# Issuing queue of the final output stores: from the sync engine to the scalar engine

A Trainium2 kernel in raw Bass, reviewed for correctness before it was run.

## The reference

~~~python
import numpy as np
import jax
import jax.numpy as jnp
def _softmax(x, axis=-1):
    return jax.nn.softmax(x, axis=axis)
def _gelu(x):
    return jax.nn.gelu(x, approximate=True)
def _silu(x):
    return jax.nn.silu(x)
def _sigmoid(x):
    return jax.nn.sigmoid(x)
def _layernorm(x, axis=-1, eps=1e-05):
    m = jnp.mean(x, axis=axis, keepdims=True)
    v = jnp.var(x, axis=axis, keepdims=True)
    return (x - m) / jnp.sqrt(v + eps)
def _scatter_add(tgt, idx, src, axis=0):
    return tgt.at[idx].add(src)
def _segment_sum(src, seg, n):
    return jax.ops.segment_sum(src, seg, n)
kernel_name = 'mk_flamingo_gated_d1_seqx_r8_5054a7'
def setup_inputs(seed: int=0):
    np.random.seed(seed)
    _w = jnp.asarray
    def _rec_inputs():
        import jax
        import jax.numpy as jnp
        _rk = jax.random.key(seed)
        x = 7.22e-05 + 1 * jax.random.normal(jax.random.fold_in(_rk, 1), (8, 128, 512), jnp.float32)
        _lenS = 128 - jax.random.randint(jax.random.fold_in(_rk, 7), (8,), 0, max(1, 128 // 4) + 1, jnp.int32)
        _lenS2 = 128 - jax.random.randint(jax.random.fold_in(_rk, 8), (8,), 0, max(1, 128 // 4) + 1, jnp.int32)
        _ctx_4096P = jax.random.normal(jax.random.fold_in(_rk, 11), (8, 16, 512), jnp.float32)
        _ctx_4096c = jax.random.dirichlet(jax.random.fold_in(_rk, 511), 0.3 * jnp.ones((16,), jnp.float32), (8, 128))
        _ctx_4096t = jnp.einsum('bsk,bkd->bsd', _ctx_4096c, _ctx_4096P)
        _ctx_4096t = _ctx_4096t * jax.lax.rsqrt(jnp.mean(jnp.square(_ctx_4096t)) + 1e-12) * 0.953939
        ctx_4096 = 4.13588e-05 + 0.999923 * (_ctx_4096t + 0.3 * jax.random.normal(jax.random.fold_in(_rk, 611), (8, 128, 512), jnp.float32))
        _validS = jnp.arange(128)[None, :] < _lenS[:, None]
        _validS2 = jnp.arange(128)[None, :] < _lenS2[:, None]
        _causal = jnp.tril(jnp.ones((128, 128), dtype=bool))
        mask_BxSxS2_bk0 = jnp.logical_not(jnp.broadcast_to(_validS2[:, None, :], (8, 128, 128)))
        _g = jax.random.normal(jax.random.fold_in(_rk, 9001), (2, 1), jnp.float32)
        _g = jnp.sign(_g) * jnp.maximum(jnp.abs(_g), 1.0) + (_g == 0) * 1.0
        g_xattn = _g[0]
        g_ffn = _g[1]
        return (x, ctx_4096, mask_BxSxS2_bk0, g_xattn, g_ffn)
    x, ctx_4096, mask_BxSxS2_bk0, g_xattn, g_ffn = _rec_inputs()
    def _L0_xattn_setup():
        import jax, jax.numpy as jnp
        import numpy as np
        B, LQ, LK, D, H, DH = (2, 128, 128, 512, 32, 128)
        EPS = 1e-05
        def _rmsnorm(x, weight):
            var = jnp.mean(jnp.square(x), axis=-1, keepdims=True)
            return x * jax.lax.rsqrt(var + EPS) * weight
        key = jax.random.key(seed)
        ks = jax.random.split(key, 8)
        scale = 0.02
        return {'hidden_states': jax.random.normal(ks[0], (B, LQ, D), jnp.float32), 'key_value_states': jax.random.normal(ks[1], (B, LK, D), jnp.float32), 'attention_mask': jax.random.randint(ks[2], (B, LQ, LK), 0, 2) > 0, 'position_bias': jax.random.normal(ks[3], (H, LQ, LK), jnp.float32), 'ln_weight': jnp.ones((D,), jnp.float32), 'w_q': jax.random.normal(ks[4], (H * DH, D), jnp.float32) * scale, 'w_k': jax.random.normal(ks[5], (H * DH, D), jnp.float32) * scale, 'w_v': jax.random.normal(ks[6], (H * DH, D), jnp.float32) * scale, 'w_out': jax.random.normal(ks[7], (D, H * DH), jnp.float32) * scale}
    _L0_xattn_all = _L0_xattn_setup()
    _L0_xattn_in = {k: v for k, v in _L0_xattn_all.items() if k in ('position_bias', 'ln_weight', 'w_q', 'w_k', 'w_v', 'w_out')}
    del _L0_xattn_all
    def _L0_ffn_setup():
        import jax, jax.numpy as jnp
        import numpy as np
        DIM = 512
        INTER = 128
        E = 16
        GROUPS = 4
        LIM = 2
        K = 2
        SHARED_INTER = 2 * INTER
        SCALE = 1.0
        key = jax.random.key(seed)
        ks = jax.random.split(key, 16)
        def n(k, shape, s=0.02):
            return jax.random.normal(k, shape, jnp.float32) * s
        return {'x': jax.random.normal(ks[0], (1, 256, DIM), jnp.float32), 'router_w': n(ks[1], (DIM, E)), 'router_b': n(ks[2], (E,)), 'router_bias': n(ks[3], (E,), 1.0), 'ew1': n(ks[4], (E, DIM, INTER)), 'eb1': n(ks[5], (E, INTER)), 'ew2': n(ks[6], (E, DIM, INTER)), 'eb2': n(ks[7], (E, INTER)), 'ew3': n(ks[8], (E, INTER, DIM)), 'eb3': n(ks[9], (E, DIM)), 'sw1': n(ks[10], (DIM, SHARED_INTER)), 'sb1': n(ks[11], (SHARED_INTER,)), 'sw2': n(ks[12], (DIM, SHARED_INTER)), 'sb2': n(ks[13], (SHARED_INTER,)), 'sw3': n(ks[14], (SHARED_INTER, DIM)), 'sb3': n(ks[15], (DIM,))}
    _L0_ffn_all = _L0_ffn_setup()
    _L0_ffn_in = {k: v for k, v in _L0_ffn_all.items() if k in ('router_w', 'router_b', 'router_bias', 'ew1', 'eb1', 'ew2', 'eb2', 'ew3', 'eb3', 'sw1', 'sb1', 'sw2', 'sb2', 'sw3', 'sb3')}
    del _L0_ffn_all
    return {'x': x, 'ctx_4096': ctx_4096, 'mask_BxSxS2_bk0': mask_BxSxS2_bk0, 'g_xattn': g_xattn, 'g_ffn': g_ffn, 'L0_xattn_position_bias': _L0_xattn_in['position_bias'], 'L0_xattn_ln_weight': _L0_xattn_in['ln_weight'], 'L0_xattn_w_q': _L0_xattn_in['w_q'], 'L0_xattn_w_k': _L0_xattn_in['w_k'], 'L0_xattn_w_v': _L0_xattn_in['w_v'], 'L0_xattn_w_out': _L0_xattn_in['w_out'], 'L0_ffn_router_w': _L0_ffn_in['router_w'], 'L0_ffn_router_b': _L0_ffn_in['router_b'], 'L0_ffn_router_bias': _L0_ffn_in['router_bias'], 'L0_ffn_ew1': _L0_ffn_in['ew1'], 'L0_ffn_eb1': _L0_ffn_in['eb1'], 'L0_ffn_ew2': _L0_ffn_in['ew2'], 'L0_ffn_eb2': _L0_ffn_in['eb2'], 'L0_ffn_ew3': _L0_ffn_in['ew3'], 'L0_ffn_eb3': _L0_ffn_in['eb3'], 'L0_ffn_sw1': _L0_ffn_in['sw1'], 'L0_ffn_sb1': _L0_ffn_in['sb1'], 'L0_ffn_sw2': _L0_ffn_in['sw2'], 'L0_ffn_sb2': _L0_ffn_in['sb2'], 'L0_ffn_sw3': _L0_ffn_in['sw3'], 'L0_ffn_sb3': _L0_ffn_in['sb3']}
def reference(x, ctx_4096, mask_BxSxS2_bk0, g_xattn, g_ffn, L0_xattn_position_bias, L0_xattn_ln_weight, L0_xattn_w_q, L0_xattn_w_k, L0_xattn_w_v, L0_xattn_w_out, L0_ffn_router_w, L0_ffn_router_b, L0_ffn_router_bias, L0_ffn_ew1, L0_ffn_eb1, L0_ffn_ew2, L0_ffn_eb2, L0_ffn_ew3, L0_ffn_eb3, L0_ffn_sw1, L0_ffn_sb1, L0_ffn_sw2, L0_ffn_sb2, L0_ffn_sw3, L0_ffn_sb3):
    import jax
    import jax.numpy as jnp
    def _L0_xattn_ref(hidden_states, key_value_states, attention_mask, position_bias, ln_weight, w_q, w_k, w_v, w_out):
        import jax, jax.numpy as jnp
        import numpy as np
        B, LQ, LK, D, H, DH = (2, 128, 128, 512, 32, 128)
        EPS = 1e-05
        def _rmsnorm(x, weight):
            var = jnp.mean(jnp.square(x), axis=-1, keepdims=True)
            return x * jax.lax.rsqrt(var + EPS) * weight
        x = _rmsnorm(hidden_states, ln_weight)
        b, lq, _ = x.shape
        lk = key_value_states.shape[1]
        h_q = (x @ w_q.T).reshape(b, lq, H, DH)
        h_k = (key_value_states @ w_k.T).reshape(b, lk, H, DH)
        h_v = (key_value_states @ w_v.T).reshape(b, lk, H, DH)
        score = jnp.einsum('bqhd,bkhd->bhqk', h_q, h_k)
        score = score + position_bias[None]
        m = attention_mask[:, None]
        score = jnp.where(m, score, -jnp.inf)
        score = jax.nn.softmax(score, axis=-1)
        score = jnp.where(m, score, 0.0)
        attn = jnp.einsum('bhqk,bkhd->bqhd', score, h_v).reshape(b, lq, H * DH)
        out = attn @ w_out.T
        return hidden_states + out
    def _L0_ffn_ref(x, router_w, router_b, router_bias, ew1, eb1, ew2, eb2, ew3, eb3, sw1, sb1, sw2, sb2, sw3, sb3):
        import jax, jax.numpy as jnp
        import numpy as np
        DIM = 512
        INTER = 128
        E = 16
        GROUPS = 4
        LIM = 2
        K = 2
        SHARED_INTER = 2 * INTER
        SCALE = 1.0
        shape = x.shape
        xt = x.reshape(-1, DIM)
        T = xt.shape[0]
        logits = xt @ router_w + router_b
        scores = jax.nn.softmax(logits.astype(jnp.float32), axis=-1) + router_bias
        g = scores.reshape(T, GROUPS, E // GROUPS)
        _, gidx = jax.lax.top_k(g.max(axis=-1), LIM)
        keep = jnp.zeros((T, GROUPS), bool).at[jnp.arange(T)[:, None], gidx].set(True)
        masked = jnp.where(keep[:, :, None], g, -jnp.inf).reshape(T, E)
        _, idx = jax.lax.top_k(masked, K)
        vals = (jnp.take_along_axis(scores, idx, axis=1) * SCALE).astype(x.dtype)
        gate = jnp.zeros((T, E), x.dtype).at[jnp.arange(T)[:, None], idx].add(vals)
        def step(y, p):
            w1, b1, w2, b2, w3, b3, ge = p
            h = jax.nn.silu(xt @ w1 + b1) * (xt @ w2 + b2)
            return (y + ge[:, None] * (h @ w3 + b3), None)
        y, _ = jax.lax.scan(step, jnp.zeros_like(xt), (ew1, eb1, ew2, eb2, ew3, eb3, gate.T))
        z = jax.nn.silu(xt @ sw1 + sb1) * (xt @ sw2 + sb2) @ sw3 + sb3
        return (y + z).reshape(shape)
    x = x + jnp.tanh(g_xattn[0]) * _L0_xattn_ref(_layernorm(x, axis=-1), ctx_4096, mask_BxSxS2_bk0, L0_xattn_position_bias, L0_xattn_ln_weight, L0_xattn_w_q, L0_xattn_w_k, L0_xattn_w_v, L0_xattn_w_out)
    x = x + jnp.tanh(g_ffn[0]) * _L0_ffn_ref(_layernorm(x, axis=-1), L0_ffn_router_w, L0_ffn_router_b, L0_ffn_router_bias, L0_ffn_ew1, L0_ffn_eb1, L0_ffn_ew2, L0_ffn_eb2, L0_ffn_ew3, L0_ffn_eb3, L0_ffn_sw1, L0_ffn_sb1, L0_ffn_sw2, L0_ffn_sb2, L0_ffn_sw3, L0_ffn_sb3)
    return x
_drawn_inputs = setup_inputs
def setup_inputs(seed=0):
    import zlib
    import numpy as np
    out = dict(_drawn_inputs(seed))
    spreads = {'L0_xattn_ln_weight': (1.0, 0.537)}
    factors = {'L0_ffn_router_w': 25.632,
     'L0_ffn_router_b': 200.0,
     'L0_ffn_eb1': 37.328,
     'L0_ffn_eb2': 37.029,
     'L0_ffn_sw1': 3.157,
     'L0_ffn_sb1': 8.0,
     'L0_ffn_sw2': 3.073,
     'L0_ffn_sb2': 8.0,
     'L0_ffn_sw3': 3.085,
     'L0_ffn_sb3': 5.416}
    for name, (base, spread) in spreads.items():
        noise = np.random.default_rng([zlib.crc32(name.encode()), seed]).standard_normal(out[name].shape)
        drawn = base * np.exp(spread * noise) if base else spread * noise
        out[name] = jnp.asarray(drawn.astype(out[name].dtype))
    for name, factor in factors.items():
        out[name] = (out[name] * factor).astype(out[name].dtype)
    return out
~~~

## The kernel before

This version passed the check below.

Parts that the change does not touch are left out, as marked.

~~~python
from contextlib import ExitStack
import concourse.bass as bass
from concourse import mybir
F32 = mybir.dt.float32
F32R = mybir.dt.float32r
I32 = mybir.dt.int32
U8 = mybir.dt.uint8
ALU = mybir.AluOpType
ACT = mybir.ActivationFunctionType
AX = mybir.AxisListType
P = 128
B = 8
D = 512
C = D // P
T = B * P
H = 32
G = 4
NG = H // G
HALF = T // 2
BH = B // 2
E = 16
EG = 4
EM = E // EG
SH = 2
TOP = 2
NB = (TOP * T + E * (P - 1)) // P
NS = NB + 1
XB = 11
assert NS == H
GP = 32
W12 = 2 * C * P
EPS = 1e-5
BIG = 1e30
# ... lines 34 to 36 left out
def build(nc, x, ctxT, mask, gains, pbias, lnw, wqk, wv, wo, sw12, sw3, ew12, eb12, ew3, rw, rb, b3, out):
    with ExitStack() as stack:
# ... lines 39 to 65 left out
        xT_lo = place("xT_lo", [P, C, T], F32R, at_xT + C * T * 4)
        acc = place("acc", [P, B, D], F32)
        at_wo = room(2 * G * D * 4)
        wo_hi = place("wo_hi", [P, G, D], F32R, at_wo)
# ... lines 70 to 106 left out
        token_no = place("token_no", [P, B], F32)
        slot_at = place("slot_at", [P, TOP * B], I32)
        base_i = place("base_i", [P, TOP * B], I32)
        ones = place("ones", [P, P], F32)
        before = place("before", [P, P], F32)
# ... lines 112 to 144 left out
        at_w12 = [at_qk + n * (2 * W12 + 8) * 4 for n in range(SH)]
        block_hot = place("block_hot", [P, TOP * B, NS], F32, at_w12[0])
        token_part = place("token_part", [P, TOP * B, NS], F32R, at_w12[0] + TOP * B * NS * 4)
        assert 2 * TOP * B * NS <= 2 * W12
        row_hot = place("row_hot", [P, TOP * B, P], F32R, at_w12[1])
        assert TOP * B * P * 4 <= 2 * W12 * 4
        cursor = [at_w12[0]]
        def several(name, cols, count=2):
# ... lines 153 to 159 left out
        DX = D + E
        xb = [place("xb0", [P, DX], F32, cursor[0])]
        assert cursor[0] + DX * 4 <= at_w12[1] + 2 * W12 * 4
        XB_FIRST = 1 + 2 * T * 4 // (DX * 4)
# ... lines 164 to 189 left out
        first_slot = small("first_slot", [P, E])
        slot_f = small("slot_f", [P, TOP * B])
        slot_i = small("slot_i", [P, TOP * B], I32)
        block_i, row_i = small("block_i", [P, TOP * B], I32), small("row_i", [P, TOP * B], I32)
        block_f, row_f = small("block_f", [P, TOP * B]), small("row_f", [P, TOP * B])
        block_no_i = small("block_no_i", [1, NS], I32)
        block_no = small("block_no", [1, NS])
# ... lines 197 to 209 left out
        def bank(name):
            return stack.enter_context(nc.psum_tensor(name, [P, D], F32))
# ... lines 212 to 222 left out
        x_rows = nc.dram_tensor("x_rows", (T, DX), F32, kind="Internal").ap()
        y_slots = nc.dram_tensor("y_slots", (NS * P, D), F32, kind="Internal").ap()
        x_row_blocks = x_rows.rearrange("(b p) d -> b p d", p=P)
        y_slot_blocks = y_slots.rearrange("(b p) d -> b p d", p=P)
        def sem(name):
            return stack.enter_context(nc.semaphore(name))
# ... lines 229 to 236 left out
        ew12_in, ew3_in = sem("ew12_in"), sem("ew3_in")
        xb_in = [sem(f"xb_in{n}") for n in range(XB)]
        bias_in, x_rows_in, cleared = sem("bias_in"), sem("x_rows_in"), sem("cleared")
        y_stored = [sem("y_stored0"), sem("y_stored1")]
        y_pick_in = [sem(f"y_pick_in{t}") for t in range(B)]
        ctx_hi_done, ctx_split = sem("ctx_hi_done"), sem("ctx_split")
        wqk_hi_done, wqk_split = sem("wqk_hi_done"), sem("wqk_split")
        wv_hi_done, wv_split = sem("wv_hi_done"), sem("wv_split")
        wo_hi_done, wo_split = sem("wo_hi_done"), sem("wo_split")
        w12_hi_done, w12_split = sem("w12_hi_done"), sem("w12_split")
        w3_hi_done, w3_split = sem("w3_hi_done"), sem("w3_split")
        rw_split = sem("rw_split")
        x_normed, residual_added, shift_ready, logits_copied, logitsT_psum = map(
            sem, ("x_normed", "residual_added", "shift_ready", "logits_copied", "logitsT_psum"))
        ident_done, mask_done, gain_done = sem("ident_done"), sem("mask_done"), sem("gain_done")
        rank_done, rms_ready, ln_ready = map(sem, ("rank_done", "rms_ready", "ln_ready"))
        var_ready, rstd_ready, half_done = sem("var_ready"), sem("rstd_ready"), sem("half_done")
        xn_ready, xT_psum, xT_hi_done, xT_split = map(sem, ("xn_ready", "xT_psum", "xT_hi_done", "xT_split"))
        qk_psum, qk_sbuf, v_psum, v_sbuf = map(sem, ("qk_psum", "qk_sbuf", "v_psum", "v_sbuf"))
        o_psum, o_added = sem("o_psum"), sem("o_added")
        bias_ready, score_psum, score_biased, max_done, exp_done = map(
            sem, ("bias_ready", "score_psum", "score_biased", "max_done", "exp_done"))
        row_scaled = sem("row_scaled")
        probs_ready, pT_psum, pT_sbuf, attn_psum, attn_hi_done, attn_split = map(
            sem, ("probs_ready", "pT_psum", "pT_sbuf", "attn_psum", "attn_hi_done", "attn_split"))
        logits_psum, logits_read, router_in, router_exp, gates_done = map(
            sem, ("logits_psum", "logits_read", "router_in", "router_exp", "gates_done"))
        h_psum, silu_done, h_gated, h_hi_done, h_split = map(
            sem, ("h_psum", "silu_done", "h_gated", "h_hi_done", "h_split"))
        gT_psum, gT_sbuf, shared_psum, shared_added = map(
            sem, ("gT_psum", "gT_sbuf", "shared_psum", "shared_added"))
        const_done, counts_ready, rank_psum, slots_ready, owner_ready = map(
            sem, ("const_done", "counts_ready", "rank_psum", "slots_ready", "owner_ready"))
        tokens_hot, token_psum, token_ready, gates_out_ready, gates_known = map(
            sem, ("tokens_hot", "token_psum", "token_ready", "gates_out_ready", "gates_known"))
        h2_done = sem("h2_done")
        xbT_psum, xbT_sbuf, hb_psum, hb_biased, silu_b_done, hb_gated, hbT_psum, hbT_sbuf, yb_psum, yb_sbuf = map(
            sem, ("xbT_psum", "xbT_sbuf", "hb_psum", "hb_biased", "silu_b_done", "hb_gated", "hbT_psum",
                  "hbT_sbuf", "yb_psum", "yb_sbuf"))
        stores_known = sem("stores_known")
        b3_hi_done, b3_split, gates_hi_done = map(sem, ("b3_hi_done", "b3_split", "gates_hi_done"))
        stored = sem("stored")
        dve_chain = sem("dve_chain")
        block = stack.enter_context(nc.Block())
        @block.sync
        def _(sp):
            for c in range(C):
                sp.dma_start(ctx_raw[:, c], ctxT[:, c]).then_inc(ctx_in[c], 16)
                sp.dma_start(wv_raw[:, c], wv[0, :, c]).then_inc(ctx_in[c], 16)
            for t in range(B):
                sp.dma_start(acc[:, t], x[t]).then_inc(x_in[t], 16)
            sp.dma_start(wqk_raw[:, 0], wqk[0]).then_inc(wqk_in[0], 16)
            def load_step(g, j, first):
                i = G * g + j
                if j == 0 and not first:
                    need(sp, v_psum, B * g)
                    sp.dma_start(wv_raw[:], wv[g]).then_inc(wv_in, 16)
                need(sp, bias_ready, i - 1)
                sp.dma_start(pos_bias[:, j % 2], pbias[i]).then_inc(pos_in[j % 2], 16)
                need(sp, qk_psum, 4 * i)
                sp.dma_start(wqk_raw[:, (j + 1) % 2], wqk[i + 1]).then_inc(wqk_in[(j + 1) % 2], 16)
                sp.dma_start(y_slot_blocks[i].rearrange("p (c k) -> p c k", c=C),
                             ones[:].unsqueeze(1).broadcast_to([P, C, P])).then_inc(cleared, 16)
                if j == 2:
                    need(sp, o_psum, B * g)
                    sp.dma_start(wo_raw[:], wo[g]).then_inc(wo_in, 16)
            sp.dma_start(rw_raw[:], rw).then_inc(rw_in, 16)
            sp.dma_start(rb_s[:], rb.partition_broadcast(P)).then_inc(rb_in, 16)
            sp.wait_ge(const_done, 1)
            for j in range(G):
                load_step(0, j, True)
            with sp.Fori(1, NG) as g:
                for j in range(G):
                    load_step(g, j, False)
            sp.wait_ge(v_psum, B * NG)
            sp.dma_start(x_res[:], x.rearrange("t p d -> p t d")).then_inc(x_res_in, 16)
            sp.wait_ge(attn_psum, 2 * H)
            for n in range(SH):
                sp.dma_start(w12_raw[n][:], sw12[n]).then_inc(w12_in[n], 16)
                sp.dma_start(w3_raw[n][:], sw3[n]).then_inc(w3_in[n], 16)
            sp.wait_ge(wqk_split, H + 1)
            sp.wait_ge(residual_added, B)
            for n in range(0, E, E // 4):
                sp.dma_start(ew12_s[:, n:n + E // 4], ew12[n:n + E // 4].rearrange("e p c k -> p e c k"))\
                  .then_inc(ew12_in, 16)
            sp.wait_ge(o_psum, B * NG)
            sp.dma_start(b3_raw[:], b3).then_inc(b3_in, 16)
            for t in range(B):
                sp.wait_ge(xn_ready, B + t + 1)
                sp.dma_start(x_row_blocks[t][:, 0:D], x2n[:, t]).then_inc(x_rows_in, 16)
            sp.wait_ge(x_rows_in, 16 * B)
            sp.wait_ge(xT_psum, 2 * B)
            sp.dma_start(bias_all[:], eb12.partition_broadcast(P)).then_inc(bias_in, 16)
            sp.wait_ge(gates_out_ready, 1)
            sp.dma_start(x_rows[:, D:].rearrange("(b p) e -> p b e", p=P), gates_out[:]).then_inc(x_rows_in, 16)
            sp.wait_ge(h_psum, 4 * SH)
            for n in range(4):
                some = slice(n * E // 4, (n + 1) * E // 4)
                if n == 0:
                    sp.wait_ge(logitsT_psum, 2)
                sp.dma_start(w3_s[:, some], ew3[some].rearrange("e p d -> p e d")).then_inc(ew3_in, 16)
            sp.wait_ge(cleared, 16 * NS)
            for b in range(NB):
                sp.wait_ge(yb_sbuf, b + 1)
                sp.dma_start(y_slot_blocks[b], y_out[b % 2][:]).then_inc(y_stored[b % 2], 16)
            for t in range(B):
                sp.wait_ge(y_pick_in[t], 16 * TOP)
                sp.dma_start(out[t], acc[:, t]).then_inc(stored, 16)
            sp.wait_ge(stored, 16 * B)
        @block.gpsimd
        def _(pool):
            nc.gpsimd.memset(ident[:], 0.0).then_inc(ident_done, 1)
            pool.wait_ge(ident_done, 1)
            nc.gpsimd.affine_select(out=ident[:], in_=ident[:], compare_op=ALU.not_equal, fill=1.0,
                                    base=0, pattern=[[-1, P]], channel_multiplier=1).then_inc(ident_done, 1)
            nc.gpsimd.memset(ones[:], 1.0).then_inc(const_done, 1)
            nc.gpsimd.memset(before[:], 1.0).then_inc(const_done, 1)
            pool.wait_ge(const_done, 2)
            nc.gpsimd.affine_select(out=before[:], in_=before[:], compare_op=ALU.is_gt, fill=0.0,
                                    base=0, pattern=[[1, P]], channel_multiplier=-1).then_inc(const_done, 1)
            nc.gpsimd.memset(minus_half[:], -0.5).then_inc(half_done, 1)
            pool.wait_ge(half_done, 1)
            def to_minus_half(dst, src, count):
                pool.wait_ge(var_ready, count)
                nc.gpsimd.tensor_tensor(dst, src, minus_half[:, 0:src.shape[1]], ALU.pow).then_inc(rstd_ready, 1)
            to_minus_half(rstd[:], rstd[:], 1)
            to_minus_half(rms[:], rms[:], 2)
            def bias_step(g, j, first):
                i = G * g + j
                if first and j == 0:
                    pool.wait_ge(mask_done, 1)
                pool.wait_ge(pos_in[j % 2], 16 * (2 * g + j // 2 + 1))
                need(pool, score_biased, 2 * i)
                nc.gpsimd.tensor_tensor(score_bias[:], mask_bias[:],
                                        pos_bias[:, j % 2].unsqueeze(1).broadcast_to([P, B, P]),
                                        ALU.add).then_inc(bias_ready, 1)
            for j in range(G):
                bias_step(0, j, True)
            with pool.Fori(1, NG) as g:
                for j in range(G):
                    bias_step(g, j, False)
            for t in range(B):
                to_minus_half(rstd[:, t:t + 1], rstd[:, t:t + 1], 3 + t)
                pool.wait_ge(rstd_ready, 3 + t)
                nc.gpsimd.tensor_tensor(shift[:, t:t + 1], neg_mean[:, t:t + 1], rstd[:, t:t + 1],
                                        ALU.mult).then_inc(shift_ready, 1)
            pool.wait_ge(o_psum, B * NG)
            nc.gpsimd.iota(rank_i[:], pattern=[[0, B], [-1, E]], base=E, channel_multiplier=0).then_inc(rank_done, 1)
            nc.gpsimd.iota(block_no_i[:], pattern=[[1, NS]], base=0, channel_multiplier=0).then_inc(rank_done, 1)
            nc.gpsimd.memset(gates[:, :, 0:1], 1.0).then_inc(rank_done, 1)
            nc.gpsimd.memset(gates3[:], 0.0).then_inc(rank_done, 1)
            nc.gpsimd.iota(round_up_i[:], pattern=[[-1, 2]], base=1, channel_multiplier=0).then_inc(rank_done, 1)
            for n in range(2):
                nc.gpsimd.memset(scan[n][:, 0:E // 2], 0.0).then_inc(rank_done, 1)
            nc.gpsimd.memset(cum[:, 0, :], 0.0).then_inc(rank_done, 1)
            nc.gpsimd.iota(row_no_i[:], pattern=[[1, P]], base=0, channel_multiplier=0).then_inc(rank_done, 1)
            nc.gpsimd.iota(slot_no_i[:], pattern=[[1, NS]], base=0, channel_multiplier=0).then_inc(rank_done, 1)
            nc.gpsimd.iota(token_no_i[:], pattern=[[P, B]], base=0, channel_multiplier=1).then_inc(rank_done, 1)
            for padded in (masks_before, sums[0], sums[1]):
                nc.gpsimd.memset(padded[:, 0:B], 0.0).then_inc(rank_done, 1)
            def load_x(b):
                nc.gpsimd.indirect_dma_start(
                    out=xb[b % XB][:], out_offset=None, in_=x_rows,
                    in_offset=bass.IndirectOffsetOnAxis(ap=token_of[:, b:b + 1], axis=0),
                    bounds_check=T - 1, oob_is_err=False).then_inc(xb_in[b % XB], 16)
            pool.wait_ge(h_split, 2 * SH)
            pool.wait_ge(x_rows_in, 16 * (B + 1))
            pool.wait_ge(token_ready, 1)
            for b in range(NB):
                if b == XB_FIRST:
                    pool.wait_ge(shared_psum, B)
                if b >= XB:
                    pool.wait_ge(yb_sbuf, b - XB + 1)
                load_x(b)
            pool.wait_ge(stores_known, 1)
            stores = [pool.value_load(stores_i[0:1, k:k + 1], min_val=P, max_val=16 * NB) for k in range(2)]
            for k in range(2):
                pool.wait_ge(y_stored[k], stores[k])
            nc.gpsimd.tensor_tensor(slot_at[:], base_i[:], row_i[:], ALU.add).then_inc(slots_ready, 1)
            pool.wait_ge(shared_added, B)
            pool.wait_ge(slots_ready, 1)
            def pick_up(n, t):
                nc.gpsimd.indirect_dma_start(
                    out=acc[:, t], out_offset=None, in_=y_slots,
                    in_offset=bass.IndirectOffsetOnAxis(ap=slot_at[:, n * B + t:n * B + t + 1], axis=0),
                    bounds_check=NB * P - 1, oob_is_err=True, compute_op=ALU.add).then_inc(y_pick_in[t], 16)
            for t in range(B):
                pick_up(0, t)
            for t in range(B):
                pool.wait_ge(y_pick_in[t], 16)
                pick_up(1, t)
        @block.tensor
        def _(pe):
            def three(psum, pairs, closed=True):
                n = len(pairs)
                for k, (l_hi, l_lo, r_hi, r_lo) in enumerate(pairs):
                    nc.tensor.matmul(psum, l_lo, r_hi, start=(k == 0), stop=False)
                    nc.tensor.matmul(psum, l_hi, r_lo, start=False, stop=False)
                    last = nc.tensor.matmul(psum, l_hi, r_hi, start=False, stop=(closed and k == n - 1))
                return last
            def cols(t, w=P):
                return slice(t * w, (t + 1) * w)
            def turn_tokens(src, t, psum):
                for c in range(C):
                    last = nc.tensor.transpose(psum[t][:, cols(c)], src[:, t, cols(c)], ident[:])
                last.then_inc(xT_psum, 1)
            def project_qk(g, j, which, half):
                hi, lo = (xT_hi, xT_lo) if which == 0 else (ctx_hi, ctx_lo)
                tok = cols(half, HALF)
                three(ps_job[half][:], [(wqk_hi[:, j % 2, which, c], wqk_lo[:, j % 2, which, c],
                                         hi[:, c, tok], lo[:, c, tok]) for c in range(C)]).then_inc(qk_psum, 1)
            def project_v(t):
                three(ps_job[t % 2][:], [(ctx_hi[:, c, cols(t)], ctx_lo[:, c, cols(t)], wv_hi[:, c], wv_lo[:, c])
# ... lines 450 to 661 left out
            def slot_table(psum, part):
                for k in range(TOP * B):
                    last = nc.tensor.matmul(psum, row_hot[:, k], part[:, k], start=(k == 0), stop=(k == TOP * B - 1))
                return last
            for n in range(SH):
# ... lines 667 to 739 left out
        def _(act):
# ... lines 741 to 781 left out
            for t in range(B):
                scaled(xn[:, t], acc[:, t], rms_scale[:, t:t + 1], rms_shift[:, t:t + 1]).then_inc(x_normed, 1)
                if t >= 1:
                    take_first_v(t - 1)
# ... lines 786 to 796 left out
                        tokens_hi(t, t, ps_x)
                take_qk(i, 1, kT, 1)
                if not before:
                    for t in range(3, B):
                        tokens_hi(t, t, ps_x)
                take_qk(i, 2, qT, 0)
                if before:
                    take_pT(i - 1)
                take_qk(i, 3, qT, 1)
                if before:
                    take_attn_hi(i - 1, (j - 1) % G)
                if j == 0 and not first:
                    for t in range(B):
                        take_v(g, t)
            for j in range(G):
                head_step(0, j, True)
                for t in (2 * j, 2 * j + 1):
                    scaled(acc[:, t], acc[:, t], rstd[:, t:t + 1], shift[:, t:t + 1]).then_inc(ln_ready, 1)
            with act.Fori(1, NG) as g:
                for j in range(G):
                    head_step(g, j, False)
            exps(H - 1, 0)
            exps(H - 1, 1)
            take_pT(H - 1)
            take_attn_hi(H - 1, G - 1)
            def split_w12(n):
                act.wait_ge(w12_in[n], 16)
                copy(w12_hi[n][:].rearrange("p w c k -> p (w c k)"), w12_raw[n][:, 0:W12]).then_inc(w12_hi_done, 1)
            def split_w3(n):
                act.wait_ge(w3_in[n], 16)
                copy(w3_hi[n][:], w3_raw[n][:]).then_inc(w3_hi_done, 1)
            def normalise_x2(t):
                act.wait_ge(shift_ready, t + 1)
                scaled(x2n[:, t], acc[:, t], rstd[:, t:t + 1], shift[:, t:t + 1]).then_inc(xn_ready, 1)
            for t in range(B):
                normalise_x2(t)
                if t >= 1:
                    tokens_hi(t - 1, B + t - 1, ps_x2)
                if t in (1, 3):
                    split_w12(t // 2)
                if t in (4, 5):
                    split_w3(t - 4)
            tokens_hi(B - 1, 2 * B - 1, ps_x2)
            for half in range(2):
                act.wait_ge(logitsT_psum, half + 1)
                copy(logitsT[:, half * HALF:(half + 1) * HALF], ps_score[half][0:E, :]).then_inc(logits_copied, 1)
            act.wait_ge(router_in, 1)
            nc.scalar.activation(rt[1][:], rt[1][:], ACT.Exp).then_inc(router_exp, 1)
            def hidden(n, half):
                k = 2 * n + half
                act.wait_ge(h_psum, 2 * k + 1)
                if n:
                    act.wait_ge(h_split, k - 1)
                nc.scalar.activation(silu[:, half], ps_h1[half][:], ACT.Silu,
                                     bias=w12_raw[n][:, W12:W12 + 1]).then_inc(silu_done, 1)
                act.wait_ge(h_psum, 2 * k + 2)
                nc.scalar.activation(hT[:, half], ps_h2[half][:], ACT.Identity,
                                     bias=w12_raw[n][:, W12 + 1:W12 + 2]).then_inc(h2_done, 1)
            def hidden_hi(n, half):
                act.wait_ge(h_gated, 2 * n + half + 1)
                copy(hT_hi[n][:, half * HALF:(half + 1) * HALF], hT[:, half]).then_inc(h_hi_done, 1)
            for half in range(2):
                hidden(0, half)
            for half in range(2):
                hidden_hi(0, half)
            for half in range(2):
                hidden(1, half)
            for half in range(2):
                hidden_hi(1, half)
            act.wait_ge(gates_known, 1)
            copy(gates_hi[:], gates[:]).then_inc(gates_hi_done, 1)
            act.wait_ge(gates_hi_done, 1)
            for part in (0, 2):
                copy(gates3[:, :, part, 0:E + 1], gates_hi[:]).then_inc(gates_done, 1)
            for half in range(2):
                act.wait_ge(gT_psum, half + 1)
                copy(gT[:, half * HALF:(half + 1) * HALF], (ps_score, ps_turn)[half][0][0:3 * GP, :]).then_inc(gT_sbuf, 1)
            def take_xbT(b):
                k = b % 2
                act.wait_ge(xbT_psum, b + 1)
                copy(xbT[k][:], ps_turn[k][:]).then_inc(xbT_sbuf, 1)
            def take_y(b):
                k = b % 2
                act.wait_ge(yb_psum, b + 1)
                if b >= 2:
                    act.wait_ge(y_stored[k], 16 * (b // 2))
                nc.scalar.activation(y_out[k][:], ps_job[k][:], ACT.Copy,
                                     scale=xb[b % XB][:, bass.ds(owners[b] + D, 1)]).then_inc(yb_sbuf, 1)
            def owner_of(b):
                return act.value_load(owner[0:1, b:b + 1], min_val=0, max_val=E - 1)
            take_xbT(0)
            take_xbT(1)
            act.wait_ge(owner_ready, 1)
            owners = [owner_of(0)]
            for b in range(NB):
                k = b % 2
                act.wait_ge(hb_biased, b + 1)
                nc.scalar.activation(silu_b[k][:], h_b[k][:, 0:P], ACT.Silu).then_inc(silu_b_done, 1)
                if b + 2 < NB:
                    take_xbT(b + 2)
                if b >= 1:
                    take_y(b - 1)
                if b + 1 < NB:
                    owners.append(owner_of(b + 1))
            take_y(NB - 1)
        @block.vector
        def _(dve):
            V = nc.vector
            links = [0]
            def chain(ins):
                links[0] += 1
                ins.then_inc(dve_chain, 1)
                dve.wait_ge(dve_chain, links[0])
            def split(hi, lo, raw, in_sem, in_count, hi_sem, done_sem, count):
                dve.wait_ge(in_sem, in_count)
                V.tensor_copy(hi, raw).then_inc(hi_sem, 1)
                dve.wait_ge(hi_sem, count)
                V.tensor_tensor(lo, raw, hi, ALU.subtract).then_inc(done_sem, 1)
            def tokens_lo(t, n, psum):
                dve.wait_ge(xT_hi_done, n + 1)
                tok = slice(t * P, (t + 1) * P)
                V.tensor_tensor(xT_lo[:, :, tok], psum[t][:].rearrange("p (c k) -> p c k", c=C),
                                xT_hi[:, :, tok], ALU.subtract).then_inc(xT_split, 1)
            for c in range(C):
                dve.wait_ge(ctx_in[c], 32)
                V.tensor_copy(wv_hi[:, c], wv_raw[:, c]).then_inc(wv_hi_done, 1)
                dve.wait_ge(wv_hi_done, c + 1)
                V.tensor_tensor(wv_lo[:, c], wv_raw[:, c], wv_hi[:, c], ALU.subtract).then_inc(wv_split, 1)
                dve.wait_ge(ctx_hi_done, c + 1)
                V.tensor_tensor(ctx_lo[:, c], ctx_raw[:, c], ctx_hi[:, c], ALU.subtract).then_inc(ctx_split, 1)
            for t in range(B):
                dve.wait_ge(x_in[t], 16)
                last = V.bn_stats(stats[:, t], acc[:, t])
            chain(last)
            for t in range(B):
                last = V.bn_aggr(mean_var[:, t], stats[:, t])
            chain(last)
            V.tensor_scalar(rstd[:], mean_var[:, :, 1], EPS, None, ALU.add).then_inc(var_ready, 1)
            dve.wait_ge(wqk_in[0], 16)
            V.tensor_copy(wqk_hi[:, 0], wqk_raw[:, 0]).then_inc(wqk_hi_done, 1)
            dve.wait_ge(rstd_ready, 1)
            V.scalar_tensor_tensor(out=shift[:], in0=mean_var[:, :, 0], scalar=-1.0, in1=rstd[:],
                                   op0=ALU.mult, op1=ALU.mult)
            chain(V.tensor_tensor(rms[:], mean_var[:, :, 1], rstd[:], ALU.mult))
            chain(V.tensor_tensor(rms[:], rms[:], rstd[:], ALU.mult))
            V.tensor_scalar(rms[:], rms[:], EPS, None, ALU.add).then_inc(var_ready, 1)
            dve.wait_ge(wqk_hi_done, 1)
            V.tensor_tensor(wqk_lo[:, 0], wqk_raw[:, 0], wqk_hi[:, 0], ALU.subtract).then_inc(wqk_split, 1)
            dve.wait_ge(rstd_ready, 2)
            V.tensor_tensor(rms_shift[:], shift[:], rms[:], ALU.mult)
            V.tensor_tensor(rms_scale[:], rstd[:], rms[:], ALU.mult).then_inc(rms_ready, 1)
            dve.wait_ge(lnw_in, 16)
            for t in range(B):
                dve.wait_ge(x_normed, t + 1)
                V.tensor_tensor(xn[:, t], xn[:, t], lnw_s[:], ALU.mult).then_inc(xn_ready, 1)
            for t in range(B):
                tokens_lo(t, t, ps_x)
            dve.wait_ge(mask_in, 16)
            V.tensor_scalar(mask_bias[:], mask_u8[:], -1.0, BIG, ALU.add, ALU.mult).then_inc(mask_done, 1)
            dve.wait_ge(mask_done, 1)
            chain(V.tensor_reduce(any_mask[:], mask_bias[:], AX.X, ALU.max))
            chain(V.tensor_scalar(any_mask[:], any_mask[:], -1.0, None, ALU.is_ge))
            dve.wait_ge(rw_in, 16)
            chain(V.tensor_copy(rw_hi[:], rw_raw[:]))
            V.tensor_tensor(rw_lo[:], rw_raw[:], rw_hi[:], ALU.subtract).then_inc(rw_split, 1)
            def bias_and_max(i):
                dve.wait_ge(bias_ready, i + 1)
                for half in range(2):
                    dve.wait_ge(score_psum, 2 * i + 1 + half)
                    V.tensor_tensor(probs[:, half], ps_score[half][:].rearrange("p (b k) -> p b k", b=BH),
                                    score_bias[:, BH * half:BH * (half + 1)], ALU.add).then_inc(score_biased, 1)
                for half in range(2):
                    dve.wait_ge(score_biased, 2 * i + 1 + half)
                    V.tensor_reduce(neg_max[:, half], probs[:, half], AX.X, ALU.max, negate=True).then_inc(max_done, 1)
            def normalise(i, count):
                for half in range(2):
                    dve.wait_ge(exp_done, 2 * i + 1 + half)
                    V.reciprocal(row_inv[:, half], row_sum[:, half]).then_inc(count, 1)
                    dve.wait_ge(count, 4 * i + 2 * half + 1)
                    V.tensor_tensor(row_scale[:, half], row_inv[:, half], any_mask[:, BH * half:BH * (half + 1)],
                                    ALU.mult).then_inc(count, 1)
                    dve.wait_ge(count, 4 * i + 2 * half + 2)
                    V.tensor_tensor(probs[:, half], probs[:, half],
                                    row_scale[:, half].unsqueeze(2).broadcast_to([P, BH, P]),
                                    ALU.mult).then_inc(probs_ready, 1)
            def take_attn_lo(i, slot):
                for half in range(2):
                    dve.wait_ge(attn_hi_done, 2 * i + 1 + half)
                    tok = slice(half * HALF, (half + 1) * HALF)
                    V.tensor_tensor(attn_lo[:, slot, tok], ps_attn[half][:], attn_hi[:, slot, tok],
                                    ALU.subtract).then_inc(attn_split, 1)
            def add_out(g, t):
                dve.wait_ge(o_psum, B * g + t + 1)
                return V.tensor_tensor(acc[:, t], ps_job[t % 2][:], acc[:, t], ALU.add)
            def head_step(g, j, first):
                i = G * g + j
                before = not (first and j == 0)
                if before:
                    bias_and_max(i - 1)
                if j == 0 and not first:
                    split(wv_hi[:], wv_lo[:], wv_raw[:], wv_in, 16 * g, wv_hi_done, wv_split, C + g)
                if j == 1 and not first:
                    for t in range(B):
                        add_out(g - 1, t).then_inc(o_added, 1)
                n = (j + 1) % 2
                if before:
                    normalise(i - 1, row_scaled)
                split(wqk_hi[:, n], wqk_lo[:, n], wqk_raw[:, n], wqk_in[n], 16 * (2 * g + (j + 1) // 2 + 1),
                      wqk_hi_done, wqk_split, i + 2)
                if j == 3:
                    split(wo_hi[:], wo_lo[:], wo_raw[:], wo_in, 16 * (g + 1), wo_hi_done, wo_split, g + 1)
# ... lines 1008 to 1015 left out
            def add_residual(t):
                V.scalar_tensor_tensor(out=acc[:, t], in0=acc[:, t], scalar=gain[:, 0:1], in1=x_res[:, t],
                                       op0=ALU.mult, op1=ALU.add).then_inc(residual_added, 1)
            bias_and_max(H - 1)
# ... lines 1020 to 1035 left out
            for t in range(B):
                dve.wait_ge(o_psum, B * (NG - 1) + t + 1)
                dve.wait_ge(residual_added, t + 1)
                V.scalar_tensor_tensor(out=acc[:, t], in0=ps_out[t % 4][:], scalar=gain[:, 0:1], in1=acc[:, t],
                                       op0=ALU.mult, op1=ALU.add).then_inc(o_added, 1)
                dve.wait_ge(o_added, B * (NG - 1) + t + 1)
                chain(V.bn_stats(stats[:, t], acc[:, t]))
                chain(V.bn_aggr(mean_var[:, t], stats[:, t]))
                V.tensor_scalar(neg_mean[:, t:t + 1], mean_var[:, t, 0:1], -1.0, None, ALU.mult)
# ... lines 1045 to 1138 left out
            chain(V.scalar_tensor_tensor(
                out=slots[:], in0=first_slot[:].unsqueeze(1).broadcast_to([P, B, E]), scalar=float(P),
                in1=ps_score[1][:, 0:B * E].rearrange("p (t e) -> p t e", t=B), op0=ALU.mult, op1=ALU.add))
            for n in range(TOP):
                chain(V.tensor_tensor(rt[9][:], picked[n][:], slots[:], ALU.mult))
                chain(V.tensor_reduce(slot_f[:, n * B:(n + 1) * B], rt[9][:], AX.X, ALU.add))
# ... lines 1145 to 1152 left out
            dve.wait_ge(h_psum, 4)
            chain(V.tensor_tensor(block_hot[:], slot_no[:].unsqueeze(1).broadcast_to([P, TOP * B, NS]),
                                  block_f[:].unsqueeze(2).broadcast_to([P, TOP * B, NS]), ALU.is_equal))
            V.tensor_tensor(token_part[:].rearrange("p (n t) s -> p n t s", n=TOP),
                            block_hot[:].rearrange("p (n t) s -> p n t s", n=TOP),
                            token_no[:].unsqueeze(1).unsqueeze(3).broadcast_to([P, TOP, B, NS]), ALU.mult)
            dve.wait_ge(h_psum, 4 * SH)
            V.tensor_tensor(row_hot[:], row_no[:].unsqueeze(1).broadcast_to([P, TOP * B, P]),
                            row_f[:].unsqueeze(2).broadcast_to([P, TOP * B, P]), ALU.is_equal).then_inc(tokens_hot, 1)
            gate_h(1, 0)
            gate_h(1, 1)
# ... lines 1164 to 1170 left out
            def add_shared(t):
                dve.wait_ge(shared_psum, t + 1)
                V.scalar_tensor_tensor(out=acc[:, t], in0=ps_y[t % 4][:], scalar=gain[:, 1:2], in1=acc[:, t],
                                       op0=ALU.mult, op1=ALU.add).then_inc(shared_added, 1)
            add_shared(0)
# ... lines 1176 to 1207 left out
def kernel(x, ctx_4096, mask_BxSxS2_bk0, g_xattn, g_ffn, L0_xattn_position_bias, L0_xattn_ln_weight,
# ... lines 1209 to 1251 left out
    for name in arrays:
        a = arrays[name] = np.ascontiguousarray(arrays[name])
        args.append(nc.dram_tensor(f"{name}_dram", a.shape, mybir.dt.from_np(a.dtype), kind="ExternalInput").ap())
    out = nc.dram_tensor("out_dram", (B, P, D), F32, kind="ExternalOutput").ap()
# ... lines 1256 to 1259 left out
~~~

## The change

The last step writes the eight finished token tiles of `acc` to `out`, each once both expert contributions have been accumulated into it. The change issues these eight stores from the scalar engine's DMA queue, after its last expert evacuation, instead of from the sync engine behind the 31 slot stores. Each store keeps its own wait on `y_pick_in[t]`. The sync engine keeps the final wait on `stored`, so the kernel still ends only after the output has landed.

~~~diff
--- before.py
+++ after.py
@@ -338,11 +338,8 @@
             sp.wait_ge(cleared, 16 * NS)
             for b in range(NB):
                 sp.wait_ge(yb_sbuf, b + 1)
                 sp.dma_start(y_slot_blocks[b], y_out[b % 2][:]).then_inc(y_stored[b % 2], 16)
-            for t in range(B):
-                sp.wait_ge(y_pick_in[t], 16 * TOP)
-                sp.dma_start(out[t], acc[:, t]).then_inc(stored, 16)
             sp.wait_ge(stored, 16 * B)
         @block.gpsimd
         def _(pool):
             nc.gpsimd.memset(ident[:], 0.0).then_inc(ident_done, 1)
@@ -898,8 +895,11 @@
                     take_y(b - 1)
                 if b + 1 < NB:
                     owners.append(owner_of(b + 1))
             take_y(NB - 1)
+            for t in range(B):
+                act.wait_ge(y_pick_in[t], 16 * TOP)
+                act.dma_start(out[t], acc[:, t]).then_inc(stored, 16)
         @block.vector
         def _(dve):
             V = nc.vector
             links = [0]
~~~

## The check

The check is the build for the chip, then a run in the instruction-level simulator with its race detector on. The run must end, and the outputs must be finite and agree with the reference within bounds. The ways it can end:

A. it passes
B. a data race: two accesses to the same memory (SBUF, PSUM or DRAM) that nothing orders, a PSUM bank conflict among them
C. a semaphore race: a wait that different increments can meet, or an increment or clear that is not ordered with a wait and can change what the wait sees
D. deadlock or hang: instructions wait on each other for ever, whether the build finds the cycle, the simulator stops, or the run times out
E. NaN or inf turns up in an output or on the way
F. wrong values: finite, but they differ from the reference by more than the check allows
G. a read of memory that was never written or still holds another tile's data, or an access out of bounds
H. the build refuses the kernel: no space, an operand or instruction that the hardware rules do not allow, or a check of the builder such as low-precision accumulation
I. the chip stops the program with an error

## The review, before the run

The change adds no buffer and no semaphore. It moves eight waits and eight DMAs to another in-order stream, so the risks are a new circular wait, a lost ordering that the sync queue gave by position, and wrong counts.

**Circular wait (riskiest).** The scalar engine now blocks on `act.wait_ge(y_pick_in[t], 16 * TOP)`.
- The increments come from the GpSimd `pick_up` calls. These wait for `y_stored[k]`, `slots_ready` and `shared_added` at B.
- `y_stored` comes from the sync loop `for b in range(NB)`, which waits for `yb_sbuf` up to 31. The scalar engine makes all 31 of those increments in `take_y(0)` to `take_y(NB - 1)`, before the new loop.
- `take_y(30)` waits for `y_stored[0]` at 16 * 15 = 240. Blocks 0, 2, ..., 28 are 15 stores, so it is met. `take_y(29)` waits for 224 on `y_stored[1]`, met by the 14 stores of blocks 1 to 27.
- `shared_added` comes from the vector engine. Whatever it needs from the scalar engine (`gT_sbuf`, `silu_b_done`, `xbT_sbuf` and so on) is issued earlier in program order. The new loop is the last thing in the scalar stream, so no engine can need something queued behind it.
- The sync engine ends on `sp.wait_ge(stored, 16 * B)` after its 31 slot stores, and none of its work is due after that wait. No cycle results.

**Counts.** Each `y_pick_in[t]` gets 16 from `pick_up(0, t)` and 16 from `pick_up(1, t)`. The total of 32 equals `16 * TOP`, and 32 is reachable only when both are complete. GpSimd waits for 16 before it issues the second, so the two are never in flight together on one semaphore. `stored` gets 8 * 16 = 128 from the scalar queue only, and the wait is for all 128, so the completion order of the eight stores does not matter.

**`acc`.** The vector engine writes it in `add_shared`, and the accumulating DMAs then add to it. GpSimd waits `shared_added` at B before the first pick-up. A wait on `y_pick_in[t]` at 32 therefore also carries the vector writes to the scalar queue, as it did to the sync queue. Nothing writes `acc[:, t]` after the second pick-up. The wait sits on the issuing sequencer directly before its DMA.

**Order lost by changing queues.** The output stores used to follow the slot stores on one queue. The Trainium skill's page on DMA says that a shared queue does not order completion and that only the full semaphore count does, so no valid ordering depended on that. The stores write `out` from `acc`; the slot stores write `y_slots` from `y_out`. These memories are disjoint. The pick-ups' reads of `y_slots` keep their register-held waits on `y_stored`. Those are untouched, and so is the time at which GpSimd may proceed.

**End of the run.** The last slot stores may have no later waiter of their own if their blocks are unused. That was equally so before. The sync engine still issues them before it waits on `stored`.

**Build rules.** A plain copy from the scalar queue is a legal hardware-generated DMA. Shapes are unchanged: `out[t]` and `acc[:, t]` are both [128, 512] fp32, with static addresses. `y_pick_in`, `stored`, `acc` and `out` all come from the enclosing `build` scope. The scalar stream holds register values in `owners`, but a static copy should need none.

**PSUM, numerics, uninitialised reads.** No bank is touched, no arithmetic changes, and all eight tiles are still stored exactly once.

The place deserving least trust is the scalar wait on `y_pick_in`, because it is a compute engine blocking on a long chain through GpSimd and sync. Its position after `take_y(NB - 1)` closes that doubt.

Chances: A 95%, B 1%, C 1%, D 1%, E 0.2%, F 0.5%, G 0.3%, H 0.8%, I 0.2%.

Forecast: A.

## The result

The version failed with a semaphore race.

~~~text
SemaphoreRace: The program ends on core 0 but no engine of the core is ordered after these semaphore increments. Wait for each on core 0 before the program ends (a plain Pool drain also waits for Pool's own DMAs):
  semaphore $145 y_stored0: SP (I-467) (incremented it to 256)
  semaphore $146 y_stored1: SP (I-465) (incremented it to 240)
~~~

## The repair

A later version passed the same check. Against the failing version:

~~~diff
--- before.py
+++ after.py
@@ -333,18 +333,20 @@
             for n in range(4):
                 some = slice(n * E // 4, (n + 1) * E // 4)
                 if n == 0:
                     sp.wait_ge(logitsT_psum, 2)
                 sp.dma_start(w3_s[:, some], ew3[some].rearrange("e p d -> p e d")).then_inc(ew3_in, 16)
             sp.wait_ge(cleared, 16 * NS)
             for b in range(NB):
                 sp.wait_ge(yb_sbuf, b + 1)
                 sp.dma_start(y_slot_blocks[b], y_out[b % 2][:]).then_inc(y_stored[b % 2], 16)
+            for k in range(2):
+                sp.wait_ge(y_stored[k], 16 * ((NB + 1 - k) // 2))
             sp.wait_ge(stored, 16 * B)
         @block.gpsimd
         def _(pool):
             nc.gpsimd.memset(ident[:], 0.0).then_inc(ident_done, 1)
             pool.wait_ge(ident_done, 1)
             nc.gpsimd.affine_select(out=ident[:], in_=ident[:], compare_op=ALU.not_equal, fill=1.0,
                                     base=0, pattern=[[-1, P]], channel_multiplier=1).then_inc(ident_done, 1)
             nc.gpsimd.memset(ones[:], 1.0).then_inc(const_done, 1)
             nc.gpsimd.memset(before[:], 1.0).then_inc(const_done, 1)
~~~

## Why

**What lost its waiter.** `NB` is (2 * 1024 + 16 * 127) // 128 = 31. The sync loop issues `sp.dma_start(y_slot_blocks[b], y_out[b % 2][:]).then_inc(y_stored[b % 2], 16)` for b = 0 to 30. The 16 even blocks bring `y_stored0` to 256, and the 15 odd blocks bring `y_stored1` to 240. These are the two values in the message, so it names the stores of b = 30 and b = 29.

Two places among the printed lines wait on these semaphores. In `take_y`, `act.wait_ge(y_stored[k], 16 * (b // 2))` reaches at most 240 on `y_stored0` (b = 30) and 224 on `y_stored1` (b = 29). Each stops one store short, because it only protects the reuse of `y_out[k]`. On GpSimd, `pool.wait_ge(y_stored[k], stores[k])` waits for a value read at run time, between `P` and `16 * NB`. The message says that no engine is ordered after 256 and 240, so the detector did not take this wait as covering them.

**Why the version before passed.** There the eight output stores followed the slot stores on the sync queue, and `sp.wait_ge(stored, 16 * B)` waited for all eight. Both kinds of store move 128 partitions. The Trainium skill's page on DMA says that such a tile is spread over all 16 DMA engines, and that each engine's semaphore write lands only after every earlier write from that engine. The full count on `stored` therefore came after the slot stores' increments. GpSimd's wait and the waits in `take_y` were the same then, so they were not what closed the gap.

**What the change did.** The output stores now sit on the scalar queue, behind `act.wait_ge(y_pick_in[t], 16 * TOP)`. That chain leads back to the last two slot stores only through GpSimd's run-time count. The final `sp.wait_ge(stored, 16 * B)` now speaks for the scalar queue's stores. The sync engine has issued the last two slot stores by then, but no wait with a fixed value covers their completion.

**The repair.** It adds `sp.wait_ge(y_stored[k], 16 * ((NB + 1 - k) // 2))` for both k. The values are 16 * 16 = 256 and 16 * 15 = 240, exactly the two totals. In the code shown only the slot stores increment these semaphores, so each wait is met only when every store of its parity is complete. This cures the fault: the last two transfers have finished before the sync engine ends. It cannot block for ever, since the sync engine has already issued all 31 stores. The added waits are one for each semaphore, and nothing else changed. Moving the stores to the scalar queue stayed, so that move passes the check once the waits are explicit.

**Not settled.** The lines that fill `stores_i` are left out. It looks like a count of the blocks in use, but whether it was below 256 and 240 in this run, or the checker gives no credit to a register-held wait, is not shown. The detector's exact rule for same-queue order is inferred from the pass before and the failure after.

## On a chip

If GpSimd's run-time count stops short of 256 or 240, the hazard is real but narrow: the program could end while the last slot stores still read `y_out`, write `y_slots` and raise their semaphores. If GpSimd's run-time count covers every block that is picked up, `out` would still be right in that execution; that count's code is left out, and no chip run is shown. This rests on the code and on the skill's statement that only the full semaphore count shows that a DMA has landed.

## The review in hindsight

The review reached the exact spot and let it go: "The last slot stores may have no later waiter of their own if their blocks are unused. That was equally so before. The sync engine still issues them before it waits on `stored`." Issuing is not completing. The last slot stores had no fixed wait of their own before either, but the wait on `stored` then covered later DMAs of the same queue.

The earlier step "so no valid ordering depended on that" took half of the DMA page. The same page makes each engine's semaphore write land after that engine's earlier writes, and both kinds of store use all 16 engines.

The review had already computed the `take_y` waits, 240 and 224. Set against totals of 256 and 240, they leave one store of each parity with only a run-time wait on GpSimd. That comparison would have pointed, before any run, to the two stores whose cover the change removed. The deadlock analysis, the counts on `y_pick_in` and `stored`, and the ordering on `acc` were right.

## What to carry to other kernels

When a DMA moves to another queue, look for earlier DMAs on the old queue whose completion was covered only by the wait on the moved one. For each DMA semaphore, compare its final total with the largest wait on it: buffer-reuse waits usually stop short of the last transfers. A wait whose value is read at run time may not cover the total either. Before the program ends, wait for the full total explicitly.
